# A change to a kernel

A Trainium2 kernel in raw Bass. Each change is traced through the code before it is run; then its result is given, and at the end why.

## The inputs

From the reference program:

~~~python
kernel_name = 'mk_vit_tower_cls_d1_tok_img512_r4_8c1fb7'
~~~

The reference program's inputs, by name, type and shape:

~~~text
x: float32 [32, 1, 128, 128]
cls_tok: float32 [1, 1, 128]
L0_tok_W1_w: float32 [128, 256]
L0_tok_W1_b: float32 [128]
L0_tok_W1_sw: float32 [128, 256]
L0_tok_W1_sb: float32 [128]
L0_tok_W2_w: float32 [128, 256]
L0_tok_W2_b: float32 [128]
L0_tok_W2_sw: float32 [128, 256]
L0_tok_W2_sb: float32 [128]
L0_tok_W3_w: float32 [128, 128]
L0_tok_W3_b: float32 [128]
L0_tok_eps_in1: float32 [256]
L0_tok_eps_out1: float32 [128]
L0_tok_eps_in2: float32 [256]
L0_tok_eps_out2: float32 [128]
L0_attn_Wq: float32 [128, 128]
L0_attn_bq: float32 [128]
L0_attn_Wk: float32 [128, 128]
L0_attn_bk: float32 [128]
L0_attn_Wv: float32 [128, 128]
L0_attn_bv: float32 [128]
L0_attn_Wo: float32 [128, 128]
L0_attn_bo: float32 [128]
L0_attn_rel_k: float32 [137, 16]
L0_attn_rel_v: float32 [137, 16]
L0_ffn_Wr: float32 [8, 128]
L0_ffn_br: float32 [8]
L0_ffn_W1: float32 [8, 128, 256]
L0_ffn_b1: float32 [8, 256]
L0_ffn_W2: float32 [8, 256, 128]
L0_ffn_b2: float32 [8, 128]
~~~

## The kernel

This version passes the check below. Parts that the changes do not touch are left out, as marked.

~~~python
from contextlib import ExitStack
import numpy as np
import concourse.bass as bass
from concourse import mybir
ALU = mybir.AluOpType
ACT = mybir.ActivationFunctionType
AX_X = mybir.AxisListType.X
F32 = mybir.dt.float32
F32R = mybir.dt.float32r
P = 128
IMG = 32
NPATCH = 64
PAIRS = IMG // 2
TOK = IMG * NPATCH
C = 128
PIX = 256
H, HD = 8, 16
# ... lines 18 to 20 left out
E = 8
FH = 256
BLK = 512
NBLK = TOK // BLK
# ... lines 25 to 29 left out
NT = PAIRS + 1
FB = ALL // 5
K_ID, K_PE, K_E8, K_VM, K_E8T = 0, 128, 256, 384, 512
K_PM, K_HP, K_KP, K_PR, K_PRIO = 640, 644, 646, 648, 664
K_ALL = 672
# ... lines 35 to 43 left out
def constants():
# ... lines 45 to 48 left out
    pos = np.arange(NPATCH, dtype=np.float32)[:, None]
    div = np.exp(np.arange(0, C, 2, dtype=np.float32) * np.float32(-np.log(10000.0) / C))
    ang = pos * div
    pe = np.stack([np.sin(ang), np.cos(ang)], axis=-1).reshape(NPATCH, C)
    k[:, K_PE:K_PE + C] = np.concatenate([pe, pe], axis=0)
    k[:, K_E8:K_E8 + P] = p // HD == c % H
    k[:, K_VM:K_VM + P] = p % 2 == (c // HD) % 2
    k[:, K_E8T:K_E8T + P] = p % H == c // HD
    k[:, K_PM:K_PM + 2] = (p // 32) % 2 == np.arange(2)
    k[:, K_HP:K_HP + 2] = (p // HD) % 2 == np.arange(2)
    k[:, K_KP:K_KP + 2] = p // NPATCH == np.arange(2)
    k[:, K_PR:K_PR + PAIRS] = p // H == np.arange(PAIRS)
    k[:, K_PRIO:K_PRIO + E] = E - np.arange(E)[None, :]
    return k
def vit_kernel(nc, consts, x, cls_tok, W1_w, W1_b, W1_sw, W1_sb, W2_w, W2_b, W2_sw, W2_sb, W3_w, W3_b,
               eps_in1, eps_out1, eps_in2, eps_out2, Wq, bq, Wk, bk, Wv, bv, Wo, bo, rel_k, rel_v,
               Wr, br, fW1, fb1, fW2, fb2, out):
    with ExitStack() as ctx:
        def sb(name, cols, parts=P):
            return ctx.enter_context(nc.sbuf_tensor(name, [parts, cols], F32))
        def sem(name):
            return ctx.enter_context(nc.semaphore(name))
        banks = ctx.enter_context(nc.psum_tensor("banks", [P, 8 * 512], F32))
        bank = [banks[:, 512 * i:512 * (i + 1)] for i in range(8)]
        kc = sb("kc", K_ALL)
        ident = kc[:, K_ID:K_ID + P]
        region_c = sb("region_c", PJ * IMG * QC)
        PT = region_c[:, :].rearrange("p (j b q) -> p j b q", j=PJ, b=IMG)
        gate = region_c[:, 2 * TOK:3 * TOK]
        region_d = sb("region_d", 2 * 2 * ALL)
        QP = region_d[:, 0:2 * TOK].rearrange("p (j b q) -> p j b q", j=2, b=IMG)
        QPf = region_d[:, 0:2 * TOK].rearrange("p (j t) -> p j t", j=2)
        HB = region_d[:, :].rearrange("p (u s t) -> p u s t", u=2, s=2)
        pc_rep = region_d[:, 2 * TOK + 64:2 * TOK + 576].rearrange("p (u h d) -> p u h d", u=4, h=H)
# ... lines 83 to 88 left out
        QT = sb("QT", ALL)
        xn2T = QT
        KT = sb("KT", NT * P)
        acc = KT[:, :].rearrange("p (t c) -> p t c", t=NT)
# ... lines 93 to 100 left out
        OTq = OT[:, :].rearrange("p (q b) -> p q b", b=IMG)
        OTc = sb("OTc", IMG)
        vbd = sb("vbd", IMG * C)
        VBD = vbd[:, :].rearrange("p (b c) -> p b c", b=IMG)
# ... lines 105 to 110 left out
        W3T = misc[:, M_W3:M_W3 + C]
        WrT = misc[:, M_WR:M_WR + E]
        relkT = misc[:, M_RK:M_RK + 129]
        relvT = misc[:, M_RV:M_RV + 65]
        xcT = misc[:, M_XC:M_XC + 1]
# ... lines 116 to 123 stand in the diff
        wq, wk, wv, wo = (wqkvo[:, i * C:(i + 1) * C] for i in range(4))
        rows = sb("rows", P)
        vecs = sb("vecs", NVEC)
        rel_rows = sb("rel_rows", 3 * C)
        wr = sb("wr", C)
        posb = sb("posb", C)
        bob = sb("bob", C)
        brb = sb("brb", E)
        b2s = sb("b2s", C)
        clsr = sb("clsr", C)
# ... lines 134 to 136 left out
        stats = sb("stats", NT * 6)
        mv = sb("mv", NT * 2)
        ve = sb("ve", NT)
        rstd = sb("rstd", NT)
        nmr = sb("nmr", NT)
        mhalf = sb("mhalf", 4)
        clsv = sb("clsv", 8)
        kcq = sb("kcq", NPATCH)
        vcq = sb("vcq", NPATCH)
        Sc = sb("Sc", PAIRS * H)
        cx = sb("cx", 2 * QC)
        p0d = sb("p0d", 4 * NPATCH)
        sml = sb("sml", 16)
        p0x = sb("p0x", IMG)
        ptt = sb("ptt", NPATCH)
        top = sb("top", 2 * H)
        ntop = sb("ntop", 2 * H)
        esum = sb("esum", 2 * H)
        rsum = sb("rsum", 2 * H)
        nSc = sb("nSc", PAIRS * H)
        PcA = sb("PcA", PAIRS * H)
        lg = sb("lg", NT * E)
        rt = sb("rt", 4 * NT * E)
        rs_ = sb("rs_", 2 * NT)
        combT = vbd[:, 0:5 * P]
        combP = vbd[:, 5 * P:10 * P]
        comb = combP.rearrange("p (t e) -> p t e", e=32)
        early = ExitStack()
        region_a = early.enter_context(nc.sbuf_tensor("region_a", [P, 8192], F32))
        xraw = region_a[:, 0:4096].rearrange("p (s n) -> p s n", s=2)
        xperm = region_a[:, 4096:8192]
        A2 = region_a[:, :].rearrange("p (j b q) -> p j b q", j=PJ, b=IMG)
        region_b = early.enter_context(nc.sbuf_tensor("region_b", [P, 4096], F32))
        xT = region_b[:, :].rearrange("p (r t) -> p r t", r=2)
        KM = region_b[:, :].rearrange("p (t s) -> p t s", s=2)
        early.close()
        w1_sb = sb("w1_sb", E * FH)
        w2_all = sb("w2_all", E * 2 * C)
        w2_sb = w2_all[:, :].rearrange("p (e s d) -> p e s d", e=E, s=2)
        w1_hi, w1_lo, x_hi, x_lo = (ctx.enter_context(nc.sbuf_tensor(n, [P, w], F32R)) for n, w in (
            ("w1_hi", E * FH), ("w1_lo", E * FH), ("x_hi", ALL), ("x_lo", ALL)))
        names = """d_const d_rows d_bias d_w1 d_w2 d_x0 d_x1 d_x2 d_small d_rel d_rvd d_attn d_ffn d_fw1 d_out w1hi_ok w1_split
        xlo_ok xloD_ok xhi_ok vec_ps vecs_ok eo_act ei_act wn_ok wnT_ps wnT_okA wnT_ok cls_n misc_ps misc_ok nb_ok d_w0
        d_cls d_w3 xperm_ok xT_ps xT_evA xT_evD g_ps gate_ok  in_ps xi_ok y_ps h0_ok ve_ok
        rstd_ok xn_ok xnT_ps xnT_ok vz_ok q_ps k_ps v_ps QT_ok KT_ok QP_ok KM_ok VBD_ok cls_ps clsv_ok a2_ps
# ... lines 182 to 188 stand in the diff
            n = [0]
            def link(ins):
                n[0] += 1
# ... lines 192 to 197 stand in the diff
            return i - 3 if i < 12 else 0 if i < 14 else i - 5 if i < 18 else i - 3
        def out_expert(e, g):
            return 5 + 5 * e + g
        def out_bank(u):
            return 4 + u % 4
# ... lines 203 to 205 left out
        relk8 = rel_k.unsqueeze(1)
        relv8 = rel_v.unsqueeze(1)
        @block.sync
        def _(sp_):
            xv = x.rearrange("(s b) o (i r) w -> s (b o i) (r w)", s=2, i=8)
            for half in range(2):
                sp_.dma_start(xraw[:, 0, half * 1024:(half + 1) * 1024],
                              xv[0, :, half * 1024:(half + 1) * 1024]).then_inc(S[f"d_x{half}"], 16)
            for r, b in ((V_EO1, eps_out1), (V_EO2, eps_out2), (V_B1, W1_b), (V_SB1, W1_sb), (V_B2, W2_b),
                         (V_SB2, W2_sb)):
                sp_.dma_start(rows[r:r + 1, :], b.unsqueeze(0)).then_inc(S["d_rows"], 16)
            for i, w in enumerate((W2_w, W2_sw)):
                sp_.dma_start(wprep[:, 2 + i, :], w).then_inc(S["d_w2"], 16)
            sp_.dma_start(xraw[:, 1, :], xv[1]).then_inc(S["d_x2"], 16)
            for i, w in enumerate((Wq, Wk, Wv, Wo)):
                sp_.dma_start(wqkvo[:, i * C:(i + 1) * C], w).then_inc(S["d_attn"], 16)
            for par in range(2):
                src = bass.AP(tensor=rel_v.tensor, offset=rel_v.offset + 5 * HD, ap=[[HD, NPATCH], [1, QC * HD]])
                sp_.dma_start(region_d[NPATCH * par:NPATCH * par + NPATCH, 3072:3072 + QC * HD], src).then_inc(S["d_rvd"], 16)
# ... lines 225 to 233 stand in the diff
            sp_.dma_start(w1_sb[:, :].rearrange("p (e h) -> p e h", e=E), fW1.rearrange("e d h -> d e h"))\
                .then_inc(S["d_fw1"], 16)
            sp_.dma_start(w2_sb, fW2.rearrange("e (s h) d -> h e s d", s=2)).then_inc(S["d_ffn"], 16)
            for g in range(5):
                sp_.wait_ge(S["acc_ok"], 5 + 5 * (E - 1) + g + 1)
                if g < 4:
                    for f in range(4):
                        sp_.dma_start(oq[f][:, 4 * g:4 * g + 4, :],
                                      acc[32 * f:32 * f + 32, 4 * g:4 * g + 4, :]).then_inc(S["d_out"], 16)
                else:
                    sp_.dma_start(out[:, 0, :], acc[0:IMG, PAIRS, :]).then_inc(S["d_out"], 16)
            sp_.wait_ge(S["d_out"], 16 * 17)
        @block.gpsimd
        def _(pool):
# ... lines 248 to 250 left out
            for r, b in ((V_BQ, bq), (V_BK, bk), (V_BV, bv)):
                g.dma_start(rows[r:r + 1, :], b.unsqueeze(0)).then_inc(S["d_bias"], 16)
            g.dma_start(clsr[0:IMG, :], cls_tok.rearrange("a b c -> (a b) c").to_broadcast([IMG, C]))\
                .then_inc(S["d_cls"], 16)
            g.dma_start(w3[:, :], W3_w).then_inc(S["d_w3"], 16)
            g.dma_start(rel_rows[:, 0:C].rearrange("p (h d) -> p h d", h=H),
                        relk8[4:132].to_broadcast([P, H, HD])).then_inc(S["d_rel"], 16)
            g.dma_start(rel_rows[0:1, C:2 * C].rearrange("p (h d) -> p h d", h=H),
                        relk8[132:133].to_broadcast([1, H, HD])).then_inc(S["d_rel"], 16)
            g.dma_start(rel_rows[0:65, 2 * C:3 * C].rearrange("p (h d) -> p h d", h=H),
                        relv8[4:69].to_broadcast([65, H, HD])).then_inc(S["d_rel"], 16)
            g.dma_start(wr[0:E, :], Wr).then_inc(S["d_rel"], 16)
            g.dma_start(posb[:, :], W3_b.unsqueeze(0).to_broadcast([P, C])).then_inc(S["d_small"], 16)
            g.dma_start(bob[:, :], bo.unsqueeze(0).to_broadcast([P, C])).then_inc(S["d_small"], 16)
            g.dma_start(brb[:, :], br.unsqueeze(0).to_broadcast([P, E])).then_inc(S["d_small"], 16)
            for c in range(4):
                g.dma_start(b2s[32 * c:32 * c + E, :], fb2).then_inc(S["d_small"], 16)
# ... lines 268 to 271 left out
            bb = [P, BLK // NPATCH, NPATCH]
# ... lines 273 to 276 left out
            def class_key(n):
                b = slice(n * BLK, (n + 1) * BLK)
                if n == 0:
# ... lines 280 to 283 left out
                    g.memset(q0w, 0.0).then_inc(S["q0z_ok"], 1)
                pool.wait_ge(S["QT_ok"], n + 1)
                g.tensor_tensor(tc_[:, b].rearrange("p (b q) -> p b q", q=NPATCH),
                                QT[:, b].rearrange("p (b q) -> p b q", q=NPATCH),
                                kcq[:, :].unsqueeze(1).to_broadcast(bb), ALU.mult).then_inc(S["tc_ok"], 1)
            for n in range(NBLK):
                deviation(n)
            for n in range(NBLK):
                class_key(n)
            pool.wait_ge(S["d_small"], 112)
            for n in range(NBLK):
# ... lines 295 to 300 stand in the diff
                if p >= 4:
                    pool.wait_ge(S["pc_ok"], p - 3)
                g.tensor_tensor(SP[p % 4][:, 512:520], ntop[:, o], nSc[:, p * H:(p + 1) * H], ALU.subtract)\
                    .then_inc(S["dc_ok"], 1)
            def normalised(p):
# ... lines 306 to 309 left out
                rv = r_[:, 0:2 * js].rearrange("p (j s) -> p j s", j=js).unsqueeze(3).to_broadcast([P, js, 2, NPATCH])
                g.tensor_tensor(ev, ev, rv, ALU.mult).then_inc(S["pn_ok"], 1)
                g.tensor_tensor(PcA[:, p * H:(p + 1) * H], e_[:, 512:520], r_, ALU.mult).then_inc(S["pc_ok"], 1)
            def repeat(u):
# ... lines 314 to 316 left out
                g.tensor_copy(pc_rep[:, 2 * (u % 2):2 * (u % 2) + 2, :, :].rearrange("p r h d -> p (r h) d"),
                              PcA[:, 16 * u:16 * u + 16].unsqueeze(2).to_broadcast([P, 16, HD]))\
                    .then_inc(S["rep_ok"], 1)
            for p in range(PAIRS + 2):
                if p < PAIRS:
                    difference(p)
                if p >= 2:
                    normalised(p - 2)
                    if p % 2 == 1:
# ... lines 326 to 336 stand in the diff
                pool.wait_ge(S["ve2_ok"], n + 1)
                g.tensor_tensor(rstd[0:m, t], ve[0:m, t], mhalf[0:m, 0:w], ALU.pow).then_inc(S["rstd2_ok"], 1)
                pool.wait_ge(S["rstd2_ok"], n + 1)
                pool.wait_ge(S["nm_ok"], n + 1)
# ... lines 341 to 354 stand in the diff
            link = chain(act, "act_c")
            a.dma_start(kc[:, :], consts).then_inc(S["d_const"], 16)
            for i, v in enumerate((eps_in1, eps_in2)):
                a.dma_start(ei[:, i * PIX:(i + 1) * PIX], v.unsqueeze(0).to_broadcast([P, PIX]))\
                    .then_inc(S["d_w1"], 16)
            def evac_xT(t):
# ... lines 361 to 363 left out
                a.activation(dst, bank[t % 2][:, :].rearrange("p (j m) -> p m j", j=4), ACT.Copy)\
                    .then_inc(S["xT_evA"], 1)
            def mish(n):
                b = slice(n * BLK, (n + 1) * BLK)
# ... lines 368 to 371 left out
            def root_sign(i):
                b = slice(i * PIX, (i + 1) * PIX)
# ... lines 374 to 377 left out
            for i, w in enumerate((W1_w, W1_sw)):
# ... lines 379 to 389 left out
            a.activation(wnT[:, 0:256], bank[3][:, 0:256], ACT.Copy).then_inc(S["wnT_okA"], 1)
# ... lines 391 to 397 left out
            a.activation(misc[:, :], bank[2][:, 128:128 + M_ALL], ACT.Copy).then_inc(S["misc_ok"], 1)
            mish(3)
            def evac_xn(n):
                b = slice(n * BLK, (n + 1) * BLK)
                act.wait_ge(S["xnT_ps"], n + 1)
                a.activation(xnT[:, b], bank[2 + n % 2][:, :], ACT.Copy).then_inc(S["xnT_ok"], 1)
            def evac_qk(n):
                b = slice(n * BLK, (n + 1) * BLK)
# ... lines 406 to 409 left out
                a.activation(KT[:, b], bank[7][:, :], ACT.Identity, bias=vecs[:, V_BK:V_BK + 1])\
                    .then_inc(S["KT_ok"], 1)
            def evac_v(n):
# ... lines 413 to 415 left out
                for b2 in range(2):
                    for s in range(2):
                        last = a.activation(
                            VBD[NPATCH * s:NPATCH * (s + 1), 8 * n + b2:8 * n + 8:2, :]
                            .rearrange("p r (j s d) -> p r j s d", s=2, d=HD)[:, :, :, s],
                            bank[n % 2][NPATCH * b2:NPATCH * (b2 + 1), :]
                            .rearrange("p (r j s d) -> p r j s d", r=4, s=2, d=HD)[:, :, :, s], ACT.Copy)
                last.then_inc(S["VBD_ok"], 1)
            for n in range(NBLK):
# ... lines 425 to 430 left out
            act.wait_ge(S["clsv_ok"], 1)
            for i in range(8):
                act.wait_ge(S["a2_ps"], i + 1)
                a.activation(A2[:, 0:2, :, 8 * i:8 * i + 8].rearrange("p j b q -> p (j b) q"),
                             bank[a2_bank(i, 0)].rearrange("p (q m) -> p m q", q=8), ACT.Copy)\
# ... lines 436 to 444 stand in the diff
                    a.activation(cx[:, :], cx[:, :], ACT.Exp, scale=SCALE).then_inc(S["cexp_ok"], 1)
                p = i - 1
                act.wait_ge(S["top_ok"], p + 1)
                if p >= 4:
                    act.wait_ge(S["pt_ps"], p - 3)
# ... lines 450 to 455 left out
                for h in range(H):
                    last = a.activation(dst[:, h // 2, h % 2], src[:, h // 2, h % 2], ACT.Exp, scale=SCALE,
# ... lines 458 to 463 left out
            a.activation(w1_hi[:, :], w1_sb[:, :], ACT.Copy).then_inc(S["w1hi_ok"], 1)
            def evac_x2(n):
                m = BLK if n < NBLK else IMG
                act.wait_ge(S["x2T_ps"], n + 1)
# ... lines 468 to 474 stand in the diff
                v = V_FB1 + 2 * e + s
                a.activation(HB[:, e % 2, s, blk * FB:(blk + 1) * FB], bank[h_bank(i)][:, 0:FB], ACT.Gelu,
                             bias=vecs[:, v:v + 1]).then_inc(S["gelu_ok"], 1)
            def norm2(n):
                act.wait_ge(S["nmr_ok"], n + 1)
                if n >= 2:
                    act.wait_ge(S["x2T_ps"], n - 1)
                m = P if n < NBLK else IMG
                for i in range(TPB if n < NBLK else 1):
                    t = n * TPB + i
                    last = a.activation(ST[n % 2][0:m, i * C:(i + 1) * C], KT[0:m, t * C:(t + 1) * C], ACT.Identity,
# ... lines 486 to 510 stand in the diff
            a.activation(combT[0:IMG, 4 * P:4 * P + IMG], bank[6][0:IMG, 0:IMG], ACT.Copy).then_inc(S["cT_ok"], 1)
            for i in range(18, 10 * E):
                gelu(i)
        @block.vector
        def _(dve):
            v = nc.vector
            link = chain(dve, "dve_c")
            def mark(ins):
                marks[0] += 1
                ins.then_inc(S["dve_m"], 1)
                return marks[0]
            def after(n):
                dve.wait_ge(S["dve_m"], n)
# ... lines 524 to 544 left out
            for w in range(2):
# ... lines 546 to 553 left out
                v.tensor_tensor(wn[:, w, :], wn[:, w, :], wprep[:, 2 * w, :], ALU.add).then_inc(S["wn_ok"], 1)
            link(v.tensor_tensor(nb[:, 2:4], vecs[:, V_SB1:V_SB2 + 1:3], eo[:, 6:8], ALU.mult))
            v.tensor_tensor(nb[:, 0:2], nb[:, 2:4], vecs[:, V_B1:V_B2 + 1:3], ALU.add).then_inc(S["nb_ok"], 1)
# ... lines 557 to 559 left out
            link(v.bn_stats(stats[0:1, 0:6], clsr[0:1, :]))
            link(v.bn_aggr(mv[0:1, 0:2], stats[0:1, 0:6]))
            v.tensor_scalar(clsn[0:1, 1:2], mv[0:1, 1:2], EPS, None, ALU.add).then_inc(S["ve_c"], 1)
            evac_xT(5)
            dve.wait_ge(S["wnT_ps"], 2)
            v.tensor_copy(wnT[:, 256:512], bank[3][:, 256:512]).then_inc(S["wnT_ok"], 1)
            dve.wait_ge(S["rstd_c"], 1)
            link(v.tensor_copy(sml[0:1, 0:1], clsn[0:1, 2:3]))
            v.tensor_scalar(clsn[0:1, :], clsr[0:1, :], mv[0:1, 0:1], sml[0:1, 0:1], ALU.subtract, ALU.mult)\
# ... lines 569 to 571 left out
            for s in range(2):
                v.tensor_scalar(RV[:, :, s, :], rvd, kc[:, K_KP + s:K_KP + s + 1], None, ALU.mult)
            dve.wait_ge(S["d_small"], 112)
            link(v.tensor_tensor(posb[:, :], posb[:, :], kc[:, K_PE:K_PE + C], ALU.add))
            def inner(n):
                b = slice(n * BLK, (n + 1) * BLK)
                dve.wait_ge(S["in_ps"], n + 1)
                dve.wait_ge(S["gate_ok"], n + 1)
                v.scalar_tensor_tensor(xi[:, b], bank[IN_BANKS[n]][:, :], nb[:, 1:2], gate[:, b], op0=ALU.add,
                                       op1=ALU.mult).then_inc(S["xi_ok"], 1)
            def embed(n):
                b = slice(n * BLK, (n + 1) * BLK)
                dve.wait_ge(S["y_ps"], n + 1)
                v.tensor_tensor(h0[:, b].rearrange("p (t c) -> p t c", c=C),
                                bank[Y_BANKS[n]][:, :].rearrange("p (t c) -> p t c", c=C),
                                posb[:, :].unsqueeze(1).to_broadcast([P, TPB, C]), ALU.add)\
# ... lines 588 to 590 left out
            def moments(src, n, w, m, done):
# ... lines 592 to 598 left out
                if done == "ve2_ok":
                    v.tensor_scalar(nmr[0:m, n * TPB:n * TPB + w], both[:, :, 0], -1.0, None, ALU.mult)\
                        .then_inc(S["nm_ok"], 1)
                v.tensor_scalar(ve[0:m, n * TPB:n * TPB + w], both[:, :, 1],
                                EPS, None, ALU.add).then_inc(S[done], 1)
# ... lines 604 to 628 left out
            for s in range(2):
                v.tensor_scalar(RKB[:, :, s], relkT, kc[:, K_HP + s:K_HP + s + 1], None, ALU.mult)\
                    .then_inc(S["relkb_ok"], 1)
# ... lines 632 to 636 left out
            v.tensor_tensor(clsv[:, 5:6], clsv[:, 2:3], relvT[:, 64:65], ALU.add).then_inc(S["clsv_ok"], 1)
# ... lines 638 to 659 left out
            def red(g):
                dve.wait_ge(S["tcT_ps"], g + 1)
                v.tensor_reduce(Sc[:, g * 32:g * 32 + 32], bank[4 + g][:, :].rearrange("p (m d) -> p m d", d=HD), axis=AX_X,
                                op=ALU.add).then_inc(S["tc_red"], 1)
# ... lines 664 to 670 left out
            def add(p):
# ... lines 672 to 677 left out
                v.tensor_tensor(ST[p % 2].rearrange("p (g j m) -> p g j m", g=2, j=2),
                                banks[:, 0:1024].rearrange("p (g h j m) -> p g h j m", g=2, h=2, j=2)[:, :, 0],
                                A2[:, :, 2 * p:2 * p + 2, :].rearrange("p (g j) b q -> p g j (b q)", g=2), ALU.add)\
                    .then_inc(S["st_ok"], 1)
            def softmax(p, r, new, u):
                if r is not None:
                    q = slice(8 * (r % 2), 8 * (r % 2) + 8)
                    dve.wait_ge(S["e_ok"], r + 1)
                    total = mark(v.tensor_tensor(esum[:, q], esum[:, q], SP[r % 4][:, 512:520], ALU.add))
                if p is not None:
                    o = slice(8 * (p % 2), 8 * (p % 2) + 8)
# ... lines 689 to 692 left out
                if p is not None:
# ... lines 694 to 697 left out
                    v.scalar_tensor_tensor(ntop[:, o], top[:, o], -SCALE, nSc[:, p * H:(p + 1) * H], op0=ALU.mult,
# ... lines 699 to 708 left out
                if new is not None:
                    add(new)
            def probs(p):
                dve.wait_ge(S["pt_ps"], p + 1)
                v.tensor_copy(PT[:, :, 2 * p:2 * p + 2, 0:NPATCH],
# ... lines 714 to 716 left out
            def class_scores():
# ... lines 718 to 722 left out
                v.tensor_tensor(cv[:, :, 0:NPATCH], cps, m2.unsqueeze(2).to_broadcast([P, 2, NPATCH]), ALU.subtract)
                v.tensor_scalar(cv[:, :, NPATCH], m2, -1.0, c00, ALU.mult, ALU.add).then_inc(S["cx_ok"], 1)
            def class_probs():
                dve.wait_ge(S["cexp_ok"], 1)
                link(v.tensor_reduce(r2, cv, axis=AX_X, op=ALU.add))
                link(v.reciprocal(sml[:, 8:10], r2))
                v.tensor_tensor(p0d[:, :].rearrange("p (b s k) -> p b s k", b=2, s=2),
                                cv[:, :, 0:NPATCH].unsqueeze(2).to_broadcast([P, 2, 2, NPATCH]),
                                sml[:, 8:10].unsqueeze(2).unsqueeze(3).to_broadcast([P, 2, 2, NPATCH]), ALU.mult)
                link(v.tensor_tensor(sml[:, 10:12], cv[:, :, NPATCH], sml[:, 8:10], ALU.mult))
                v.tensor_tensor(p0x[:, :].rearrange("p (r b) -> p r b", b=2),
                                kc[:, K_PR:K_PR + PAIRS].unsqueeze(2).to_broadcast([P, PAIRS, 2]),
                                sml[:, 10:12].unsqueeze(1).to_broadcast([P, PAIRS, 2]), ALU.mult)\
                    .then_inc(S["p0d_ok"], 1)
            def class_turned():
                dve.wait_ge(S["p0T_ps"], 1)
                for b2 in range(2):
                    pv = bank[6][:, b2 * P:(b2 + 1) * P].rearrange("p (r j s) -> p r j s", r=PAIRS, j=PJ)
                    tv = ptt[:, :].rearrange("p (r j) -> p r j", j=PJ)
                    link(v.tensor_scalar(tv, pv[:, :, :, 1], kc[:, K_KP + 1:K_KP + 2], None, ALU.mult))
                    last = v.scalar_tensor_tensor(PT[:, :, b2:IMG:2, NPATCH].rearrange("p j r -> p r j"),
                                                  pv[:, :, :, 0], kc[:, K_KP:K_KP + 1], tv, op0=ALU.mult,
                                                  op1=ALU.add)
# ... lines 746 to 748 left out
            add(0)
            red(3)
            dve.wait_ge(S["tc_red"], 4)
            link(v.tensor_scalar(nSc[:, :], Sc[:, :], -SCALE, None, ALU.mult))
            def outputs(u):
                dve.wait_ge(S["w1_ps"], u + 1)
                o = bank[6 + u % 2][:, 0:4 * QC].rearrange("p (b q) -> p b q", b=4)
                dve.wait_ge(S["pcx_ok"], u + 1)
                v.scalar_tensor_tensor(OTq[:, :, 4 * u:4 * u + 4].rearrange("p q b -> p b q"), o[:, :, 0:NPATCH],
                                       vecs[:, V_BV:V_BV + 1], own(u), op0=ALU.add, op1=ALU.add)
                v.tensor_copy(OTc[:, 4 * u:4 * u + 4], o[:, :, NPATCH]).then_inc(S["w1_ev"], 1)
# ... lines 760 to 765 stand in the diff
                v.tensor_tensor(own(u), bank[u % 2][:, 256:512].rearrange("p (b q) -> p b q", q=NPATCH),
                                vcq[:, :].unsqueeze(1).to_broadcast([P, 4, NPATCH]), ALU.mult)\
                    .then_inc(S["pcx_ok"], 1)
            for p in range(PAIRS + 6):
                softmax(p if p < PAIRS else None, p - 2 if 0 <= p - 2 < PAIRS else None,
                        p + 1 if p + 1 < PAIRS else None, (p - 5) // 2 if 5 <= p < 20 and p % 2 == 1 else None)
                if p == PAIRS + 1:
# ... lines 773 to 775 left out
                    rv = rsum[:, 8 * ((PAIRS - 1) % 2) + 2 * js:8 * ((PAIRS - 1) % 2) + 8]\
                        .rearrange("p (j s) -> p j s", j=js).unsqueeze(3).to_broadcast([P, js, 2, NPATCH])
# ... lines 778 to 789 left out
            def attended(n):
                dve.wait_ge(S["w2_ps"], n + 1)
                o = OT[:, n * BLK:(n + 1) * BLK]
                v.tensor_tensor(o, bank[REL_BANKS[n]][:, :], o, ALU.add).then_inc(S["o_ok"], 1)
            def attended_class():
                dve.wait_ge(S["w2_ps"], 5)
                link(v.scalar_tensor_tensor(OTc[:, :], bank[4][:, 0:IMG], vecs[:, V_BV:V_BV + 1], OTc[:, :],
                                            op0=ALU.add, op1=ALU.add))
                v.scalar_tensor_tensor(OTc[:, :], bank[4][:, IMG:2 * IMG], clsv[:, 5:6], OTc[:, :], op0=ALU.mult,
                                       op1=ALU.add).then_inc(S["oc_ok"], 1)
            def residual(n):
                if n < NBLK:
                    dve.wait_ge(S["d_h0q"], 64)
                    dve.wait_ge(S["op_ps"], n + 1)
                    b = slice(n * BLK, (n + 1) * BLK)
                    v.tensor_tensor(KT[:, b], bank[OP_BANKS[n]][:, :], h0[:, b], ALU.add)\
                        .then_inc(S["h1_ok"], 1)
                    dve.wait_ge(S["h1_ok"], n + 1)
                    moments(KT, n, TPB, P, "ve2_ok")
# ... lines 809 to 830 stand in the diff
            cb = comb[:, 0:NT, 0:E]
            m1 = rs_[:, 0:NT]
# ... lines 833 to 838 stand in the diff
                            brb[:, :].unsqueeze(1).to_broadcast([P, PAIRS, E]), ALU.add)
            link(v.tensor_tensor(lv[0:IMG, PAIRS, :], lp[0:IMG, PAIRS, :], brb[0:IMG, :], ALU.add))
            link(v.tensor_reduce(m1, lv, axis=AX_X, op=ALU.max))
            v.tensor_tensor(lv, lv, over(m1), ALU.subtract).then_inc(S["lg_ok"], 1)
            dve.wait_ge(S["lexp_ok"], 1)
            link(v.tensor_reduce(m1, lv, axis=AX_X, op=ALU.add))
            link(v.reciprocal(rs_[:, NT:2 * NT], m1))
            link(v.tensor_tensor(ra, lv, over(rs_[:, NT:2 * NT]), ALU.mult))
# ... lines 847 to 851 left out
            link(v.scalar_tensor_tensor(rc, rb, -2.0, ra, op0=ALU.mult, op1=ALU.add))
# ... lines 853 to 857 left out
            link(v.tensor_tensor(rd, rb, rc, ALU.add))
            v.tensor_tensor(cb, ra, rd, ALU.mult).then_inc(S["comb_ok"], 1)
            accv = KT[:, 0:TOK].rearrange("p (g c d) -> p g c d", g=4, c=4)
            def base(u):
                dve.wait_ge(S["base_ps"], u + 1)
                if u < 4:
                    v.tensor_tensor(accv[:, :, u], bank[out_bank(u)].rearrange("p (g d) -> p g d", g=4),
                                    accv[:, :, u], ALU.add).then_inc(S["acc_ok"], 1)
                else:
                    v.tensor_tensor(acc[0:IMG, PAIRS, :], bank[out_bank(u)][0:IMG, 0:C], acc[0:IMG, PAIRS, :],
                                    ALU.add).then_inc(S["acc_ok"], 1)
            for u in range(5):
                base(u)
            for e in range(E):
                for g in range(5):
                    u = out_expert(e, g)
                    dve.wait_ge(S["y2_ps"], 5 * e + g + 1)
                    dve.wait_ge(S["acc_ok"], 5 if e == 0 else u - 4)
                    for i in range(4 if g < 4 else 1):
                        t = 4 * g + i
                        m = P if t < PAIRS else IMG
                        last = v.scalar_tensor_tensor(acc[0:m, t, :], bank[out_bank(u)][0:m, i * C:(i + 1) * C],
                                                      comb[0:m, t, e:e + 1], acc[0:m, t, :],
                                                      op0=ALU.mult, op1=ALU.add)
                    last.then_inc(S["acc_ok"], 1)
        @block.tensor
        def _(pe):
            t_ = nc.tensor
            def mm(o, l, r, start=True, stop=True):
                return t_.matmul(o, l, r, start=start, stop=stop)
# ... lines 888 to 896 left out
            def embed1(w, n):
                b = slice(n * BLK, (n + 1) * BLK)
# ... lines 899 to 904 left out
                mm(o[:, :], WnT[:, w, 0, :], xT[:, 0, b], True, False)
                mm(o[:, :], WnT[:, w, 1, :], xT[:, 1, b], False, True)\
                    .then_inc(S["g_ps" if w == 0 else "in_ps"], 1)
            def keep_warm(times, spare=7):
                for _ in range(times):
                    mm(bank[spare][:, 0:P], ident, ident)
            pe.wait_ge(S["d_const"], 16)
            keep_warm(2)
# ... lines 913 to 971 left out
            def queries_keys(n):
# ... lines 973 to 976 left out
                mm(bank[6][:, :], wq, xnT[:, b]).then_inc(S["q_ps"], 1)
                if n:
                    pe.wait_ge(S["KT_ok"], n)
                mm(bank[7][:, :], wk, xnT[:, b]).then_inc(S["k_ps"], 1)
# ... lines 981 to 992 left out
            mm(bank[2][:, CLS:CLS + 1], wq, xcT)
            mm(bank[2][:, CLS + 1:CLS + 2], wk, xcT)
            mm(bank[2][:, CLS + 2:CLS + 3], wv, xcT).then_inc(S["cls_ps"], 1)
# ... lines 996 to 1021 left out
            keep_warm(3, spare=4)
            pe.wait_ge(S["QP_ok"], 4)
            pe.wait_ge(S["xnT_ok"], 4)
            pe.wait_ge(S["relkb_ok"], 2)
            for i in range(8):
# ... lines 1027 to 1031 left out
                for q8 in range(8):
                    q = 8 * i + q8
                    for g in range(2):
                        r = slice(HALF * g, HALF * (g + 1))
                        last = mm(bank[a2_bank(i, g)][:, q8 * HALF:(q8 + 1) * HALF],
# ... lines 1037 to 1043 left out
            def scores(p):
# ... lines 1045 to 1048 left out
                else:
                    pe.wait_ge(S["st_ok"], p)
                if p >= 6 and p % 2 == 0:
                    turn_pc((p - 6) // 2)
                for b2 in range(2):
                    im = 2 * p + b2
                    for g in range(2):
                        r = slice(HALF * g, HALF * (g + 1))
                        o = bank[g][:, 0:256].rearrange("p (j b q) -> p j b q", j=2, b=2)
                        last = mm(o[:, :, b2, :],
                                  KM[r, im * NPATCH:(im + 1) * NPATCH, :].rearrange("p t s -> p (t s)"), QP[r, :, im, :])
                last.then_inc(S["s1_ps"], 1)
            def turn_scores(p):
                pe.wait_ge(S["st_ok"], p + 1)
                if p >= 2:
                    pe.wait_ge(S["top_ok"], p - 1)
                    pe.wait_ge(S["e_ok"], p - 1)
# ... lines 1066 to 1077 stand in the diff
                    pe.wait_ge(S["half_ok"], 1)
                if p >= 2:
                    pe.wait_ge(S["pt_ok"], p - 1)
                elif p == 0:
                    pe.wait_ge(S["tc_red"], 2)
# ... lines 1083 to 1085 left out
            def values(p):
# ... lines 1087 to 1092 left out
                for b2 in range(2):
                    im = 2 * p + b2
                    c0 = (im % 4) * QC
                    for j in range(PJ):
                        last = mm(bank[6 + u % 2][32 * j:32 * j + 32, c0:c0 + QC], VBD[:, im, 32 * j:32 * j + 32],
# ... lines 1098 to 1106 left out
                                        pc_rep[:, 2 * (u % 2) + i, :, :].rearrange("p h d -> p (h d)"), ident)
                last.then_inc(S["pcT_ps"], 1)
            scores(0)
            for p in range(PAIRS + 5):
                if p < PAIRS:
# ... lines 1112 to 1121 stand in the diff
                    for b2 in range(2):
                        last = t_.transpose(bank[6][:, b2 * P:(b2 + 1) * P], p0d[:, b2 * P:(b2 + 1) * P], ident)
                    last.then_inc(S["p0T_ps"], 1)
                if PAIRS <= p < PAIRS + 2:
                    if p == PAIRS:
                        pe.wait_ge(S["pcx_ok"], 5)
                    keep_warm(5 if p == PAIRS else 3, spare=0)
# ... lines 1129 to 1135 left out
            def relative(n, part):
                if n == 2:
                    pe.wait_ge(S["w1_ev"], 8)
                if n == 3:
                    pe.wait_ge(S["pcx_ok"], 8)
                for i in part:
                    q = 16 * n + i
                    for j in range(PJ):
                        last = mm(bank[REL_BANKS[n]][32 * j:32 * j + 32, i * IMG:(i + 1) * IMG],
                                  RVBD[:, 32 * (63 - q):32 * (63 - q) + 32], PT[:, j, :, q])
                if 15 in part:
                    last.then_inc(S["w2_ps"], 1)
            def relative_class():
                mm(bank[4][:, IMG:2 * IMG], kc[:, K_E8T:K_E8T + P], p0x[:, :])
                for j in range(PJ):
                    last = mm(bank[4][32 * j:32 * j + 32, 0:IMG], RVBD[:, 32 * NPATCH:32 * NPATCH + 32],
                              PT[:, j, :, NPATCH])
                last.then_inc(S["w2_ps"], 1)
            def project(n):
# ... lines 1155 to 1157 left out
                for i in range(TPB):
                    t = n * TPB + i
                    last = mm(bank[OP_BANKS[n]][:, i * C:(i + 1) * C], OT[:, t * P:(t + 1) * P], wo)
                last.then_inc(S["op_ps"], 1)
            def turn2(n):
                pe.wait_ge(S["xn2_ok"], n + 1)
                if n:
                    pe.wait_ge(S["x2T_ok"], n)
                for i in range(TPB if n < 4 else 1):
                    m = P if n < 4 else IMG
                    last = t_.transpose(bank[7][:, i * P:i * P + m], ST[n % 2][0:m, i * C:(i + 1) * C], ident[0:m, 0:m])
# ... lines 1169 to 1175 stand in the diff
                    t = slice(blk * FB, (blk + 1) * FB)
                    o = bank[h_bank(i)][:, 0:FB]
                    mm(o, w1_hi[:, w], x_hi[:, t], True, False)
                    mm(o, w1_lo[:, w], x_hi[:, t], False, False)
                    mm(o, w1_hi[:, w], x_lo[:, t], False, True).then_inc(S["h_ps"], 1)
            def router(n):
                pe.wait_ge(S["x2T_ok"], n + 1)
                for t in range(4 * n, 4 * n + TPB if n < NBLK else NT):
                    m = P if t < PAIRS else IMG
# ... lines 1185 to 1192 stand in the diff
            project(1)
            relative(2, late)
            relative(3, early)
            project(2)
# ... lines 1197 to 1235 stand in the diff
                    t = 4 * g + i
                    m = P if t < PAIRS else IMG
                    for s in range(2):
                        last = mm(bank[out_bank(u)][0:m, i * C:(i + 1) * C], HB[:, e % 2, s, t * P:t * P + m],
                                  w2_sb[:, e, s, :], s == 0, s == 1)
                last.then_inc(S["y2_ps"], 1)
            pe.wait_ge(S["d_ffn"], 16)
            pe.wait_ge(S["gelu_ok"], 14)
            pe.wait_ge(S["comb_ok"], 1)
            pe.wait_ge(S["x2T_ok"], 5)
            for g in range(4):
                t_.transpose(bank[5][:, g * P:(g + 1) * P], combP[:, g * P:(g + 1) * P], ident)
            t_.transpose(bank[6][0:IMG, 0:IMG], combP[0:IMG, 4 * P:4 * P + IMG], ident[0:IMG, 0:IMG])\
                .then_inc(S["cT_ps"], 1)
            pe.wait_ge(S["d_small"], 112)
            pe.wait_ge(S["cT_ok"], 2)
            def base(c, g, m=P):
                r = slice(32 * c, 32 * c + E)
                o = bank[out_bank(c)][0:m, g * P:(g + 1) * P] if g < 4 else bank[out_bank(4)][0:m, 0:C]
                return mm(o, combT[r, g * P:g * P + m], b2s[r, :])
            for g in range(4):
                for c in range(4):
                    last = base(c, g)
                    if g == 3:
                        last.then_inc(S["base_ps"], 1)
            up(1, 4)
            pe.wait_ge(S["acc_ok"], 1)
            base(0, 4, IMG).then_inc(S["base_ps"], 1)
            for e in range(E):
                for g in range(5):
                    down(e, g)
                if e + 2 < E:
                    for blk in range(5):
                        up(e + 2, blk)
# ... lines 1270 to 1274 left out
def kernel(**inputs):
# ... lines 1276 to 1285 left out
    args.append(nc.dram_tensor("out_0", (IMG, QC, C), _mybir.dt.float32, kind="ExternalOutput").ap())
# ... lines 1287 to 1289 left out
~~~

## The check

Each version is built for the chip and then run in the instruction-level simulator with its race detector on. The run must end, and the outputs must be finite and agree with the reference within bounds. A version can fail by a data race, a semaphore race, a deadlock, NaN or inf, wrong values, a read of memory that it has not written, or a refusal by the build. The simulator fills memory that was never written with NaN and refuses most reads of bytes that still belong to an earlier tile. The race detector takes semaphore waits and drains, with what follows from them, as order. Queue order serves between TensorE's matmuls and transposes, except in the row-tile case below; on another engine it does not order a compute instruction's write after an earlier compute instruction's read, whatever the distance. It also counts as data races, when nothing orders them, two engines on one PSUM bank and 32-partition quadrant, reads included; two matmuls from different row tiles of one tiling mode into one bank and quadrant; and two Pool instructions in which different Q7 cores both read or both write the same 16 partitions, the cores being counted from each operand's start partition. A wait on an engine's compute instruction covers its earlier compute instructions. Most reads of SBUF or PSUM bytes last written under another tensor's name are refused, padding included.

## Change 1, to the kernel above

~~~diff
--- before.py
+++ after.py
@@ -116,8 +116,8 @@
         relk_bd = sb("relk_bd", 258)
         RKB = relk_bd[:, :].rearrange("p (r s) -> p r s", s=2)
         wnT = sb("wnT", 512)
-        q0w = wnT[:, 0:248]
-        q0r = wnT[:, 256:384]
+        q0w = wnT[:, 0:56]
+        q0r = wnT[:, 64:96]
         WnT = wnT[:, :].rearrange("p (w r o) -> p w r o", w=2, r=2)
         w3 = sb("w3", C)
         wqkvo = sb("wqkvo", 4 * C)
@@ -182,7 +182,7 @@
         a2_evA a2_evD kcq_ok tc_ok q0z_ok q0_ok tcT_ps tc_red c0_ps cx_ok cexp_ok p0d_ok p0T_ps ptc_ok pc_m ve_c
         rstd_c s1_ps st_ok s_ps top_ok dc_ok e_ok r_ok half_ok pn_ok pc_ok pt_ps pt_ok w1_ps w1_ev rep_ok pcT_ps pcx_ok
         w2_ps o_ok oc_ok op_ps opc_ps h1_ok h1a_ok h1c_ok ve2_ok rstd2_ok xn2_ok x2T_ps x2T_ok  lg_ps
-        lg_ok lexp_ok comb_ok cT_ps cT_ok base_ps acc_ok h_ps gelu_ok y2_ps h0o_ok d_h0s d_h0q nm_ok nmr_ok relkb_ok dve_c dve_m act_c
+        lg_ok lexp_ok comb_ok cT_ps cT_ok base_ps acc_ok h_ps gelu_ok y2_ps cz_ok lz_ok cb_ok h0o_ok d_h0s d_h0q nm_ok nmr_ok relkb_ok dve_c dve_m act_c
         pool_c""".split()
         S = {n: sem(n) for n in names}
         def chain(eng, name):
@@ -192,6 +192,9 @@
                 ins.then_inc(S[name], 1)
                 eng.wait_ge(S[name], n[0])
             return link
+        UNITS = [(e, blk, s) for blk in range(5) for e in range(2) for s in range(2)]
+        UNITS += [(e, blk, s) for e in range(2, E) for blk in range(5) for s in range(2)]
+        unit = {u: i for i, u in enumerate(UNITS)}
         def h_bank(i):
             return i % 4 if i < 12 else 5 + i - 12 if i < 14 else (i - 2) % 4
         def h_before(i):
@@ -225,9 +228,11 @@
             ov = out.rearrange("(r b) t c -> b t r c", b=2)
             oq = out[:, 1:QC, :].rearrange("b (t f) c -> f b t c", f=4)
             sp_.wait_ge(S["h0o_ok"], 1)
+            sp_.wait_ge(S["st_ok"], 5)
             for b2 in range(2):
                 sp_.dma_start(ov[b2, 1:QC, :, :], h0v[64 * b2:64 * b2 + 64, :, :]).then_inc(S["d_h0s"], 16)
             sp_.wait_ge(S["d_h0s"], 32)
+            sp_.wait_ge(S["st_ok"], 10)
             for f in range(4):
                 sp_.dma_start(h0v[32 * f:32 * f + 32, :, :], oq[f]).then_inc(S["d_h0q"], 16)
             sp_.wait_ge(S["st_ok"], PAIRS)
@@ -295,6 +300,8 @@
                 hv = h0[:, n * BLK:(n + 1) * BLK].rearrange("p (t c) -> p t c", c=C)
                 ins = g.tensor_tensor(hv, hv, bob[:, :].unsqueeze(1).to_broadcast([P, TPB, C]), ALU.add)
             ins.then_inc(S["h0o_ok"], 1)
+            g.memset(lg[:, PAIRS * E:NT * E], 0.0).then_inc(S["lz_ok"], 1)
+            g.tensor_tensor(clsr[0:IMG, :], clsr[0:IMG, :], bob[0:IMG, :], ALU.add).then_inc(S["cb_ok"], 1)
             def difference(p):
                 o = slice(8 * (p % 2), 8 * (p % 2) + 8)
                 pool.wait_ge(S["top_ok"], p + 1)
@@ -326,11 +333,6 @@
                         repeat((p - 3) // 2)
             pool.wait_ge(S["w1hi_ok"], 1)
             g.tensor_tensor(w1_lo[:, :], w1_sb[:, :], w1_hi[:, :].bitcast(F32), ALU.subtract).then_inc(S["w1_split"], 1)
-            def low(n):
-                b = slice(n * BLK, n * BLK + (BLK if n < NBLK else IMG))
-                pool.wait_ge(S["xhi_ok"], n + 1)
-                pool.wait_ge(S["x2T_ok"], n + 1)
-                g.tensor_tensor(x_lo[:, b], xn2T[:, b], x_hi[:, b].bitcast(F32), ALU.subtract).then_inc(S["xlo_ok"], 1)
             def deviation2(n):
                 m, w = (P, TPB) if n < NBLK else (IMG, 1)
                 t = slice(n * TPB, n * TPB + w)
@@ -341,14 +343,9 @@
                 g.tensor_tensor(nmr[0:m, t], nmr[0:m, t], rstd[0:m, t], ALU.mult).then_inc(S["nmr_ok"], 1)
             deviation2(0)
             deviation2(1)
-            low(0)
             deviation2(2)
-            low(1)
             deviation2(3)
             deviation2(4)
-            low(2)
-            low(3)
-            low(4)
         @block.scalar
         def _(act):
             a = nc.scalar
@@ -436,9 +433,9 @@
                     .then_inc(S["a2_evA"], 1)
                 if i == 1:
                     act.wait_ge(S["q0z_ok"], 1)
-                    a.activation(q0w[:, 120:128], kc[:, K_E8:K_E8 + H], ACT.Copy, scale=clsv[:, 0:1])\
+                    a.activation(q0w[:, 24:32], kc[:, K_E8:K_E8 + H], ACT.Copy, scale=clsv[:, 0:1])\
                         .then_inc(S["q0_ok"], 1)
-                    a.activation(q0r, kc[:, K_E8:K_E8 + P], ACT.Copy, scale=clsv[:, 0:1]).then_inc(S["q0_ok"], 1)
+                    a.activation(q0r, kc[:, K_E8:K_E8 + 32], ACT.Copy, scale=clsv[:, 0:1]).then_inc(S["q0_ok"], 1)
             for i in range(1, PAIRS + 1):
                 if i == 4:
                     act.wait_ge(S["cx_ok"], 1)
@@ -468,7 +465,7 @@
                 a.activation(x_hi[:, n * BLK:n * BLK + m], bank[7][:, 0:m], ACT.Copy).then_inc(S["xhi_ok"], 1)
                 a.activation(xn2T[:, n * BLK:n * BLK + m], bank[7][:, 0:m], ACT.Copy).then_inc(S["x2T_ok"], 1)
             def gelu(i):
-                e, s, blk = i // 10, i % 2, (i // 2) % 5
+                e, blk, s = UNITS[i]
                 act.wait_ge(S["h_ps"], i + 1)
                 if e >= 2 and i % 10 == 0:
                     act.wait_ge(S["y2_ps"], 5 * (e - 1))
@@ -486,25 +483,29 @@
                                         bias=nmr[0:m, t:t + 1], scale=rstd[0:m, t:t + 1])
                 last.then_inc(S["xn2_ok"], 1)
             norm2(0)
+            evac_x2(0)
             norm2(1)
-            evac_x2(0)
+            for i in range(2):
+                gelu(i)
+            evac_x2(1)
             norm2(2)
-            evac_x2(1)
-            gelu(0)
-            gelu(1)
+            for i in range(2, 4):
+                gelu(i)
+            evac_x2(2)
             norm2(3)
             norm2(4)
-            evac_x2(2)
-            gelu(2)
-            gelu(3)
+            for i in range(4, 6):
+                gelu(i)
             evac_x2(3)
+            for i in range(6, 8):
+                gelu(i)
             evac_x2(4)
-            for i in range(4, 8):
+            for i in range(8, 10):
                 gelu(i)
             act.wait_ge(S["lg_ok"], 1)
             a.activation(lg[:, :], lg[:, :], ACT.Exp).then_inc(S["lexp_ok"], 1)
             a.preload_act_table_set("gelu_and_others")
-            for i in range(8, 18):
+            for i in range(10, 18):
                 gelu(i)
             act.wait_ge(S["cT_ps"], 1)
             a.activation(combT[:, 0:4 * P], bank[5][:, :], ACT.Copy).then_inc(S["cT_ok"], 1)
@@ -760,6 +761,8 @@
             def own(u):
                 return tmpx[:, 256 * (u % 2):256 * (u % 2) + 256].rearrange("p (b q) -> p b q", q=NPATCH)
             def class_key(u):
+                if u == 0:
+                    dve.wait_ge(S["cb_ok"], 1)
                 dve.wait_ge(S["pcT_ps"], u + 1)
                 if u >= 2:
                     dve.wait_ge(S["w1_ev"], u - 1)
@@ -809,22 +812,31 @@
                 else:
                     dve.wait_ge(S["h1c_ok"], 1)
                     moments(KT, n, 1, IMG, "ve2_ok")
-            link(v.memset(lg[:, PAIRS * E:NT * E], 0.0))
-            link(v.memset(combP, 0.0))
-            link(v.tensor_tensor(clsr[0:IMG, :], clsr[0:IMG, :], bob[0:IMG, :], ALU.add))
+            def low(n):
+                b = slice(n * BLK, n * BLK + (BLK if n < NBLK else IMG))
+                dve.wait_ge(S["xhi_ok"], n + 1)
+                dve.wait_ge(S["x2T_ok"], n + 1)
+                v.tensor_tensor(x_lo[:, b], xn2T[:, b], x_hi[:, b].bitcast(F32),
+                                ALU.subtract).then_inc(S["xlo_ok"], 1)
             attended(0)
             attended(1)
             residual(0)
             attended(2)
             residual(1)
+            low(0)
             attended(3)
             attended_class()
             residual(2)
+            low(1)
             residual(3)
             dve.wait_ge(S["opc_ps"], 1)
             v.tensor_tensor(KT[0:IMG, TOK:TOK + C], bank[6][0:IMG, 0:C], clsr[0:IMG, :], ALU.add)\
                 .then_inc(S["h1c_ok"], 1)
             residual(4)
+            low(2)
+            v.memset(combP, 0.0).then_inc(S["cz_ok"], 1)
+            low(3)
+            low(4)
             lv = lg[:, :].rearrange("p (t e) -> p t e", e=E)
             full = [P, NT, E]
             ra, rb, rc, rd = (rt[:, i * NT * E:(i + 1) * NT * E].rearrange("p (t e) -> p t e", e=E) for i in range(4))
@@ -833,6 +845,8 @@
             prio = kc[:, K_PRIO:K_PRIO + E].unsqueeze(1).to_broadcast(full)
             def over(r):
                 return r.unsqueeze(2).to_broadcast(full)
+            dve.wait_ge(S["cz_ok"], 1)
+            dve.wait_ge(S["lz_ok"], 1)
             dve.wait_ge(S["lg_ps"], 5)
             lp = bank[4][:, 256:256 + NT * E].rearrange("p (t e) -> p t e", e=E)
             v.tensor_tensor(lv[:, 0:PAIRS, :], lp[:, 0:PAIRS, :],
@@ -1066,12 +1080,14 @@
                 for j in range(PJ):
                     last = t_.transpose(bank[2 + p % 2][:, j * P:(j + 1) * P], ST[p % 2][:, j * P:(j + 1) * P], ident)
                 last.then_inc(S["s_ps"], 1)
-            def class_products(pairs):
-                for r in pairs:
-                    if r == 0:
-                        pe.wait_ge(S["q0_ok"], 2)
-                        pe.wait_ge(S["tc_red"], 4)
-                    mm(bank[7][:, 0:P], q0w[:, 120 - H * r:248 - H * r], KT[:, r * P:(r + 1) * P], r == 0, False)
+            def class_products(i):
+                if i == 0:
+                    pe.wait_ge(S["q0_ok"], 2)
+                    pe.wait_ge(S["tc_red"], 4)
+                for g in range(4):
+                    r = 4 * g + i
+                    mm(bank[7][32 * g:32 * g + 32, 0:P], q0w[:, 24 - H * i:56 - H * i], KT[:, r * P:(r + 1) * P],
+                       i == 0, False)
             def turn_probs(p):
                 pe.wait_ge(S["pn_ok"], p + 1)
                 if p == PAIRS - 1:
@@ -1112,10 +1128,13 @@
                     turn_scores(p)
                 if p + 1 < PAIRS:
                     scores(p + 1)
-                if p < 3:
-                    class_products(range(6 * p, min(6 * p + 6, PAIRS)))
-                if p == 2:
-                    mm(bank[7][:, 0:P], q0r, relkT[:, 65:129].unsqueeze(1).to_broadcast([P, 2, NPATCH]), False, True)
+                if p < 2:
+                    class_products(2 * p)
+                    class_products(2 * p + 1)
+                if p == 1:
+                    for g in range(4):
+                        mm(bank[7][32 * g:32 * g + 32, 0:P], q0r,
+                           relkT[:, 65:129].unsqueeze(1).to_broadcast([P, 2, NPATCH]), False, True)
                     mm(bank[7][:, P:P + 1], kc[:, K_E8:K_E8 + P], clsv[:, 4:5]).then_inc(S["c0_ps"], 1)
                 if p == 4:
                     pe.wait_ge(S["p0d_ok"], 1)
@@ -1169,7 +1188,7 @@
                 last.then_inc(S["x2T_ps"], 1)
             def up(e, blk):
                 for s in range(2):
-                    i = 10 * e + 2 * blk + s
+                    i = unit[e, blk, s]
                     if h_before(i) > 0:
                         pe.wait_ge(S["gelu_ok"], h_before(i))
                     w = slice(e * FH + s * P, e * FH + (s + 1) * P)
@@ -1185,8 +1204,12 @@
                     last = mm(bank[4][0:m, 256 + t * E:256 + (t + 1) * E], xn2T[:, t * P:t * P + m], WrT)
                 last.then_inc(S["lg_ps"], 1)
             early, late = range(0, 8), range(8, 16)
-            relative(0, range(16))
-            relative(1, early)
+            def filled(n, part):
+                for i in range(part[0], part[-1] + 1, 4):
+                    relative(n, range(i, i + 4))
+                    keep_warm(1, spare=3)
+            filled(0, range(16))
+            filled(1, early)
             project(0)
             relative(1, late)
             relative(2, early)
@@ -1197,39 +1220,42 @@
             turn2(0)
             relative(3, late)
             relative_class()
-            turn2(1)
+            pe.wait_ge(S["h1_ok"], 1)
+            keep_warm(2, spare=1)
             project(3)
             pe.wait_ge(S["oc_ok"], 1)
             mm(bank[6][0:IMG, 0:C], OTc[:, :], wo).then_inc(S["opc_ps"], 1)
             pe.wait_ge(S["w1_split"], 1)
             pe.wait_ge(S["o_ok"], 4)
-            pe.wait_ge(S["h1_ok"], 1)
             pe.wait_ge(S["xlo_ok"], 1)
             up(0, 0)
+            turn2(1)
             router(0)
-            turn2(2)
             pe.wait_ge(S["h1_ok"], 3)
+            up(1, 0)
             pe.wait_ge(S["xlo_ok"], 2)
             up(0, 1)
+            turn2(2)
             router(1)
-            turn2(3)
-            turn2(4)
+            up(1, 1)
             pe.wait_ge(S["xlo_ok"], 3)
             up(0, 2)
+            turn2(3)
             router(2)
+            pe.wait_ge(S["h1_ok"], 4)
+            pe.wait_ge(S["h1c_ok"], 1)
+            up(1, 2)
+            turn2(4)
+            pe.wait_ge(S["xlo_ok"], 4)
+            up(0, 3)
             router(3)
             router(4)
-            pe.wait_ge(S["xlo_ok"], 4)
-            up(0, 3)
+            up(1, 3)
             pe.wait_ge(S["xlo_ok"], 5)
             up(0, 4)
-            pe.wait_ge(S["h1_ok"], 4)
-            pe.wait_ge(S["h1c_ok"], 1)
-            for blk in range(4):
-                up(1, blk)
             def down(e, g):
                 need = min(5, ((g + 1) * BLK + FB - 1) // FB)
-                pe.wait_ge(S["gelu_ok"], 10 * e + 2 * need)
+                pe.wait_ge(S["gelu_ok"], unit[e, need - 1, 1] + 1)
                 u = out_expert(e, g)
                 pe.wait_ge(S["acc_ok"], u - 3)
                 for i in range(4 if g < 4 else 1):
~~~

### Trace

1. The diff, in order.
   - q0w shrinks to wnT 0:56 and q0r to wnT 64:96.
   - Semaphores cz_ok, lz_ok and cb_ok are added.
   - UNITS and unit reorder the FFN units.
   - Sync gains waits st_ok 5 and 10.
   - Pool gains the lg tail memset and the clsr add, and loses low().
   - ACT writes q0 at columns 24:32 and a 32-column q0r; gelu(i) reads UNITS, and evac/norm/gelu are reordered.
   - DVE gains the cb_ok wait, low(), a moved combP memset, and the cz_ok and lz_ok waits.
   - PE gets class_products by column tile in bank 7, keep_warm on banks 3 and 1, a new up/turn2/router order, and a new down threshold.

2. Class products. The old window put q0's eight columns at output partition 8r. The new lhsT is `q0w[:, 24 - H * i:56 - H * i]`: i=0 gives 24:56, i=3 gives 0:32. The block at 24:32 lands at local row 8i, so the output partition is 32g+8i = 8(4g+i) = 8r. For r=15 (g=3, i=3) that is 120. The p<2 loop gives i=0,1 then 2,3, so all 16 pairs. q0r copies K_E8 columns 0:32; `c % H` has period 8, so the same 32 columns serve every g. The values agree.

3. Are the accumulation bits kept? Each g writes one quadrant. The Trainium skill's PSUM page says first_mm clears a bank × the quadrants written, so start at i==0 in each quadrant leaves the other three alone. The q0r matmul adds last, and the c0 matmul with start=True comes after it and touches column P only, clearing bits but no data. All these matmuls have K=128, so no row tile differs. The wait for tc_red 4 (bank 7's earlier reader) stays at i==0.

4. wnT reuse: ACT's q0r write now falls in the w=0 half. It follows `act.wait_ge(S["q0z_ok"], 1)`, behind Pool's memset over 0:56 of that same half. Pool's own waits there are left out, but they must cover readers of w=0. q0w is memset 0:56 and read 0:56, so no unwritten column is read.

5. Pool's clsr add: has the DMA landed, and has DVE finished with raw clsr? Pool has waited QT_ok 4. ACT's misc copy precedes evac_qk, and misc holds xcT, which comes from DVE's clsn; so the chain reaches DVE's bn_stats and clsn reads, hence the class DMA. bob is covered by d_small 112. DVE's class_key(0) waits cb_ok, long before clsr is added to bank 6. The lg memset writes all partitions of columns 128:136 and DVE waits lz_ok. Both operands are SBUF, legal for Pool. combP's memset follows outputs and has cz_ok.

6. Unit numbers. UNITS for e<2 gives 4blk+2e+s; for e>=2, 20 onward equals 10e+2blk+s. PE order: up(0,0)=0,1; up(1,0)=2,3; up(0,1)=4,5; up(1,1)=6,7; up(0,2)=8,9; up(1,2)=10,11; up(0,3)=12,13; up(1,3)=14,15; up(0,4)=16,17; up(1,4)=18,19. h_ps is counted in that order. Bank reuse: 14 goes to bank 0, last user 8, waits gelu_ok 9; 18 to bank 0, last user 14, waits 15. Units 12 and 13 use banks 5 and 6 after h1_ok 4 and h1c_ok. The transposes into 5 and 6 wait gelu_ok 14. down(0,0): need=2, unit[0,1,1]+1=6. HB[0] for e=2 starts at i=20 behind y2_ps 5. All hold.

7. x_lo coverage: FB = 416. blk 0 ends at 416 (xlo 1), blk 1 at 832 (2), blk 2 at 1248 (3), blk 3 at 1664 (4), blk 4 at 2080 (5). up(1,k) always follows the wait for up(0,k), except up(1,0), which follows xlo_ok 1. Low's reads wait xhi_ok and x2T_ok. DVE writing F32R from SBUF inputs matches what Pool did.

8. Is there a cycle?
   - low(0) needs evac_x2(0), which needs turn2(0), norm2(0) and residual(0); PE reaches turn2(0) before relative(3, late), so attended(3) behind low(0) is free.
   - up(0,0) then has xlo 1. ACT holds gelu 0,1 after norm2(1), which needs residual(1), already before low(0).
   - turn2(1) leads to evac_x2(1) and low(1). h1_ok 3 comes in residual(2), before low(1).
   - Middle trip: up(0,2) needs gelu 5,6, behind norm2(4), which needs x2T_ps 3 and nmr_ok 5; turn2(2) is issued and residual(4) precedes low(2).
   - up(1,2) needs gelu 8, behind evac_x2(3), fed by turn2(3).
   - up(1,3) needs gelu 10, behind evac_x2(4), fed by turn2(4).
   - up(0,4) needs gelu 12, behind lexp; DVE needs lg_ps 5, and router(4) is already issued.
   
   No cycle.

9. Bank 7 and ST: turn2(n) waits x2T_ok n, and norm2(n) waits x2T_ps n-1, so both two-slot uses survive the reordering. Sync's st_ok 5 and 10 come from add(p), which waits on no h0 DMA.

10. keep_warm on bank 3 sits among relative(0) and the first half of relative(1), before any project. The last score transpose in bank 3 (p=15) is consumed before pn and pt. keep_warm on bank 1 follows h1_ok 1. Could REL_BANKS[3] be bank 1, unread by attended(3)? Its wait pcx_ok 8 fits bank 0 or 1. project(0) and relative(3) must use different banks since relative(3) does not wait for residual(0), and up(0,0) on banks 0,1 waits both o_ok 4 and h1_ok 1. The new h1_ok 1 before spare=1 fits OP_BANKS[0]=1. The tables are left out, so this stays undecided, with no printed line against it.

11. filled(): range(12,16) holds 15, so w2_ps rises once per n; early alone does not raise it.

12. gelu(2) now writes HB[1] (region_d from 4160) earlier. pc_rep there was last read by PE transposes before up. Other views on lines 83 to 88 are left out.

13. Printed lines close the orders, counts and values. The riskiest access is keep_warm on bank 1 next to attended(3), closed only as far as `pe.wait_ge(S["h1_ok"], 1)` and the deduced bank split; the early HB[1] write is second. The forecast is a pass, with that reservation.

Verdict before the run: it passes the check (chance of passing: 73 in 100).

### Result

The version passed the check. It also gave the right result on a Trainium2 chip.

## Why change 1 passed

A near version failed with a data race:

~~~text
PsumBankConflict: PSUM bank conflict (core 0): PE WRITE(banks) and the earlier DVE READ(banks) both use PSUM bank 1, partitions 0-31, and nothing orders them: the earlier instruction is DVE instruction #256 and engine PE is only synchronized with DVE instructions through #255.
Prior Instruction I-1380 : DVE TensorTensor wait:S[w1_ev]>=6 out=[dt.float32@tmpx_set+256:[[512, 128], [1, 256]]] in=[dt.float32@banks_set+768:[[4096, 128], [1, 256]], dt.float32@vcq_set:[[64, 128], [0, 4], [1, 64]]] op=AluOpType.mult  update:S[pcx_ok]++1
[cut]
~~~

From that version to this one:

~~~diff
--- before.py
+++ after.py
@@ -495,6 +495,8 @@
             norm2(3)
             norm2(4)
+            for i in range(4, 6):
+                gelu(i)
             evac_x2(3)
-            for i in range(4, 8):
+            for i in range(6, 8):
                 gelu(i)
             evac_x2(4)
@@ -814,5 +816,6 @@
                 b = slice(n * BLK, n * BLK + (BLK if n < NBLK else IMG))
                 dve.wait_ge(S["xhi_ok"], n + 1)
-                v.tensor_tensor(x_lo[:, b], bank[7][:, 0:BLK if n < NBLK else IMG], x_hi[:, b].bitcast(F32),
+                dve.wait_ge(S["x2T_ok"], n + 1)
+                v.tensor_tensor(x_lo[:, b], xn2T[:, b], x_hi[:, b].bitcast(F32),
                                 ALU.subtract).then_inc(S["xlo_ok"], 1)
             attended(0)
@@ -1180,5 +1183,4 @@
                 if n:
                     pe.wait_ge(S["x2T_ok"], n)
-                    pe.wait_ge(S["xlo_ok"], n)
                 for i in range(TPB if n < 4 else 1):
                     m = P if n < 4 else IMG
@@ -1206,5 +1208,5 @@
                 for i in range(part[0], part[-1] + 1, 4):
                     relative(n, range(i, i + 4))
-                    keep_warm(1, spare=1)
+                    keep_warm(1, spare=3)
             filled(0, range(16))
             filled(1, early)
~~~

The easiest place to break was a `keep_warm` filler aimed at a PSUM bank that VectorE still reads. In the near version the added filler in `filled` was `keep_warm(1, spare=1)`. The message names a PE write and a DVE read of `banks+768`, which is bank 1, columns 256:512. The read waits `S[w1_ev]>=6` and raises `pcx_ok`, so it is `class_key(7)` reading `bank[u % 2][:, 256:512]`. PE knew DVE only through #255, the read being #256. The filler writes columns 0:128, but the rule stated by the message and by the Trainium skill's PSUM page is bank × quadrant, not address.

`filled(0, ...)` and `filled(1, early)` run before `pe.wait_ge(S["pcx_ok"], 8)`, which stands in `project` for n == 0 and in `relative` for n == 3.

Here the filler is `keep_warm(1, spare=3)`. Bank 3's last score transposes are p = 15; `pe.wait_ge(S["pn_ok"], p + 1)` in `turn_probs` likely covers their readers, some of whose lines are left out. The remaining `keep_warm(2, spare=1)` stands after `relative(3, late)`, hence after `pcx_ok` 8, and after `pe.wait_ge(S["h1_ok"], 1)`. The near diff also changes other lines, among them `low`'s source, but the message points at the filler.

The trace in hindsight. Step 10 decided it: it tested both fillers, though it never noted that `class_key(7)`'s read of bank 1 is the hazard spare=3 avoids. Step 7 is false in "except up(1,0), which follows xlo_ok 1": `xlo_ok` 1 is exactly the wait in front of `up(0, 0)`, so there is no exception. Step 9 is loose in "both two-slot uses": `ST[n % 2]` has two slots, but every `turn2` writes the one `bank[7]`, which is why it waits for `x2T_ok` n; its conclusion holds. Steps 4, 5, 9 and 10 lean on left-out lines: Pool's waits before the memset, the class DMA wait, most of `add`, the bank tables and the readers of bank 3. The pass settles step 10's doubt for the simulator: `REL_BANKS[3]` is not bank 1 with its result still unread. It also clears step 12's early HB[1] write there.

To carry over. When filler matmuls are added for warmth, check every reader of the chosen PSUM bank, at any column, against the waits TensorE has already passed at that point; a wait further down the queue does not protect it.
